# Engine instructions as carriers for register-valued waits, and an unrolled top-k scan that writes its result tables directly

A Trainium2 kernel in raw Bass, reviewed for correctness before it was run.

## The reference

~~~python
import numpy as np
import jax
import jax.numpy as jnp
def _softmax(x, axis=-1):
    return jax.nn.softmax(x, axis=axis)
def _gelu(x):
    return jax.nn.gelu(x, approximate=True)
def _silu(x):
    return jax.nn.silu(x)
def _sigmoid(x):
    return jax.nn.sigmoid(x)
def _layernorm(x, axis=-1, eps=1e-05):
    m = jnp.mean(x, axis=axis, keepdims=True)
    v = jnp.var(x, axis=axis, keepdims=True)
    return (x - m) / jnp.sqrt(v + eps)
def _scatter_add(tgt, idx, src, axis=0):
    return tgt.at[idx].add(src)
def _segment_sum(src, seg, n):
    return jax.ops.segment_sum(src, seg, n)
kernel_name = 'mk_adj_preln_d4_adj_r2_f5057c'
def setup_inputs(seed: int=0):
    np.random.seed(seed)
    _w = jnp.asarray
    def _rec_inputs():
        import jax
        import jax.numpy as jnp
        _gk = jax.random.key(seed)
        x = -0.0005207 + 1.001 * jax.random.normal(jax.random.fold_in(_gk, 1), (4096, 128), jnp.float32)
        _w = (1.0 + jnp.arange(4096, dtype=jnp.float32)) ** (-0.5)
        _w = _w / _w.mean()
        _pij = jnp.clip(0.000976562 * _w[:, None] * _w[None, :], 0.0, 1.0)
        _a = jax.random.uniform(jax.random.fold_in(_gk, 2), (4096, 4096)) < _pij
        _a = jnp.logical_or(_a, jnp.eye(4096, dtype=bool))
        _af = _a.astype(jnp.float32)
        _af = _af * jax.random.uniform(jax.random.fold_in(_gk, 3), (4096, 4096), jnp.float32, 0.05, 1)
        adj = _af
        return (x, adj)
    x, adj = _rec_inputs()
    def _L0_gnn_setup():
        import jax, jax.numpy as jnp
        import numpy as np
        IN_DIM = 128
        OUT_DIM = 128
        N = 8192
        key = jax.random.key(seed)
        k_x, k_adj, k_w, k_b = jax.random.split(key, 4)
        x = jax.random.normal(k_x, (N, IN_DIM), dtype=jnp.float32)
        adj = jax.random.uniform(k_adj, (N, N), dtype=jnp.float32)
        bound = 1.0 / np.sqrt(2 * IN_DIM)
        W = jax.random.uniform(k_w, (OUT_DIM, 2 * IN_DIM), dtype=jnp.float32, minval=-bound, maxval=bound)
        b = jax.random.uniform(k_b, (OUT_DIM,), dtype=jnp.float32, minval=-bound, maxval=bound)
        return {'x': x, 'adj': adj, 'W': W, 'b': b}
    _L0_gnn_all = _L0_gnn_setup()
    _L0_gnn_in = {k: v for k, v in _L0_gnn_all.items() if k in ('W', 'b')}
    del _L0_gnn_all
    def _L1_gnn_setup():
        import jax, jax.numpy as jnp
        import numpy as np
        EPS = 1e-12
        key = jax.random.key(seed)
        k1, k2, k3, k4 = jax.random.split(key, 4)
        N, F_IN, F_OUT = (4096, 128, 128)
        x = jax.random.normal(k1, (N, F_IN), dtype=jnp.float32)
        adj = jax.random.uniform(k2, (N, N), dtype=jnp.float32)
        gain = float(np.sqrt(2.0))
        limit = gain * float(np.sqrt(6.0 / (F_IN + F_OUT)))
        W = jax.random.uniform(k3, (F_OUT, F_IN), dtype=jnp.float32, minval=-limit, maxval=limit)
        b = jax.random.uniform(k4, (F_OUT,), dtype=jnp.float32, minval=-1.0 / np.sqrt(F_IN), maxval=1.0 / np.sqrt(F_IN))
        return {'x': x, 'adj': adj, 'W': W, 'b': b}
    _L1_gnn_all = _L1_gnn_setup()
    _L1_gnn_in = {k: v for k, v in _L1_gnn_all.items() if k in ('W', 'b')}
    del _L1_gnn_all
    def _L2_gnn_setup():
        import jax, jax.numpy as jnp
        import numpy as np
        N, DIM = (8192, 128)
        def _gru_cell(x, h, W_ih, W_hh, b_ih, b_hh):
            gi = x @ W_ih.T + b_ih
            gh = h @ W_hh.T + b_hh
            i_r, i_z, i_n = jnp.split(gi, 3, axis=-1)
            h_r, h_z, h_n = jnp.split(gh, 3, axis=-1)
            r = jax.nn.sigmoid(i_r + h_r)
            z = jax.nn.sigmoid(i_z + h_z)
            n = jnp.tanh(i_n + r * h_n)
            return (1.0 - z) * n + z * h
        key = jax.random.key(seed)
        ks = jax.random.split(key, 8)
        states = jax.random.normal(ks[0], (N, DIM), dtype=jnp.float32)
        adj = jax.random.uniform(ks[1], (N, N), dtype=jnp.float32)
        s = 1.0 / np.sqrt(DIM)
        W_msg = jax.random.uniform(ks[2], (DIM, DIM), minval=-s, maxval=s, dtype=jnp.float32)
        b_msg = jax.random.uniform(ks[3], (DIM,), minval=-s, maxval=s, dtype=jnp.float32)
        W_ih = jax.random.uniform(ks[4], (3 * DIM, DIM), minval=-s, maxval=s, dtype=jnp.float32)
        W_hh = jax.random.uniform(ks[5], (3 * DIM, DIM), minval=-s, maxval=s, dtype=jnp.float32)
        b_ih = jax.random.uniform(ks[6], (3 * DIM,), minval=-s, maxval=s, dtype=jnp.float32)
        b_hh = jax.random.uniform(ks[7], (3 * DIM,), minval=-s, maxval=s, dtype=jnp.float32)
        return {'states': states, 'adj': adj, 'W_msg': W_msg, 'b_msg': b_msg, 'W_ih': W_ih, 'W_hh': W_hh, 'b_ih': b_ih, 'b_hh': b_hh}
    _L2_gnn_all = _L2_gnn_setup()
    _L2_gnn_in = {k: v for k, v in _L2_gnn_all.items() if k in ('W_msg', 'b_msg', 'W_ih', 'W_hh', 'b_ih', 'b_hh')}
    del _L2_gnn_all
    def _L3_gnn_setup():
        import jax, jax.numpy as jnp
        import numpy as np
        def _lap_mul(A, x):
            d = 1.0 / jnp.sqrt(jnp.sum(A, axis=-1))
            return d[:, None] * (A @ (d[:, None] * x))
        key = jax.random.key(seed)
        k1, k2, k3, k4, k5, k6 = jax.random.split(key, 6)
        N, D_IN, D_OUT = (2048, 128, 128)
        x = jax.random.normal(k1, (N, D_IN), dtype=jnp.float32)
        A = jax.random.uniform(k2, (N, N), dtype=jnp.float32)
        s1 = 1.0 / np.sqrt(D_IN)
        W1 = jax.random.uniform(k3, (D_IN, D_OUT), minval=-s1, maxval=s1, dtype=jnp.float32)
        b1 = jax.random.uniform(k4, (D_OUT,), minval=-s1, maxval=s1, dtype=jnp.float32)
        W2 = jax.random.uniform(k5, (D_IN, D_OUT), minval=-s1, maxval=s1, dtype=jnp.float32)
        b2 = jax.random.uniform(k6, (D_OUT,), minval=-s1, maxval=s1, dtype=jnp.float32)
        return {'x': x, 'A': A, 'W1': W1, 'b1': b1, 'W2': W2, 'b2': b2, 'sigma': 1, 'k': 4}
    _L3_gnn_all = _L3_gnn_setup()
    _L3_gnn_in = {k: v for k, v in _L3_gnn_all.items() if k in ('W1', 'b1', 'W2', 'b2')}
    del _L3_gnn_all
    return {'x': x, 'adj': adj, 'L0_gnn_W': _L0_gnn_in['W'], 'L0_gnn_b': _L0_gnn_in['b'], 'L1_gnn_W': _L1_gnn_in['W'], 'L1_gnn_b': _L1_gnn_in['b'], 'L2_gnn_W_msg': _L2_gnn_in['W_msg'], 'L2_gnn_b_msg': _L2_gnn_in['b_msg'], 'L2_gnn_W_ih': _L2_gnn_in['W_ih'], 'L2_gnn_W_hh': _L2_gnn_in['W_hh'], 'L2_gnn_b_ih': _L2_gnn_in['b_ih'], 'L2_gnn_b_hh': _L2_gnn_in['b_hh'], 'L3_gnn_W1': _L3_gnn_in['W1'], 'L3_gnn_b1': _L3_gnn_in['b1'], 'L3_gnn_W2': _L3_gnn_in['W2'], 'L3_gnn_b2': _L3_gnn_in['b2']}
def reference(x, adj, L0_gnn_W, L0_gnn_b, L1_gnn_W, L1_gnn_b, L2_gnn_W_msg, L2_gnn_b_msg, L2_gnn_W_ih, L2_gnn_W_hh, L2_gnn_b_ih, L2_gnn_b_hh, L3_gnn_W1, L3_gnn_b1, L3_gnn_W2, L3_gnn_b2):
    import jax
    import jax.numpy as jnp
    def _L0_gnn_ref(x, adj, W, b):
        import jax, jax.numpy as jnp
        import numpy as np
        IN_DIM = 128
        OUT_DIM = 128
        N = 8192
        h_N = jnp.matmul(adj, x)
        h_cat = jnp.concatenate([x, h_N], axis=-1)
        out = jnp.maximum(jnp.einsum('nd,od->no', h_cat, W) + b, 0.0)
        return out
    def _L1_gnn_ref(x, adj, W, b):
        import jax, jax.numpy as jnp
        import numpy as np
        EPS = 1e-12
        N = adj.shape[0]
        a = adj + jnp.eye(N, dtype=adj.dtype)
        dinv = jax.lax.rsqrt(jnp.sum(a, axis=-1))
        a = a * dinv[:, None] * dinv[None, :]
        h = a @ x
        h = h @ W.T + b
        norm = jnp.linalg.norm(h, axis=1, keepdims=True)
        return h / jnp.maximum(norm, EPS)
    def _L2_gnn_ref(states, adj, W_msg, b_msg, W_ih, W_hh, b_ih, b_hh):
        import jax, jax.numpy as jnp
        import numpy as np
        N, DIM = (8192, 128)
        def _gru_cell(x, h, W_ih, W_hh, b_ih, b_hh):
            gi = x @ W_ih.T + b_ih
            gh = h @ W_hh.T + b_hh
            i_r, i_z, i_n = jnp.split(gi, 3, axis=-1)
            h_r, h_z, h_n = jnp.split(gh, 3, axis=-1)
            r = jax.nn.sigmoid(i_r + h_r)
            z = jax.nn.sigmoid(i_z + h_z)
            n = jnp.tanh(i_n + r * h_n)
            return (1.0 - z) * n + z * h
        agg = adj @ states
        msg = jax.nn.relu(agg @ W_msg.T + b_msg)
        return _gru_cell(msg, states, W_ih, W_hh, b_ih, b_hh)
    def _L3_gnn_ref(x, A, W1, b1, W2, b2, sigma, k):
        import jax, jax.numpy as jnp
        import numpy as np
        def _lap_mul(A, x):
            d = 1.0 / jnp.sqrt(jnp.sum(A, axis=-1))
            return d[:, None] * (A @ (d[:, None] * x))
        z = _lap_mul(A, x) @ W1 + b1
        z = jax.nn.leaky_relu(z, negative_slope=0.1)
        sq = jnp.sum(z * z, axis=-1)
        d2 = sq[:, None] + sq[None, :] - 2.0 * (z @ z.T)
        d2 = jnp.maximum(d2, 0.0)
        S = jnp.sqrt(d2 + 1e-10)
        S = jnp.exp(-S / (2.0 * sigma))
        order = jnp.argsort(-S, axis=-1)
        ranks = jnp.argsort(order, axis=-1)
        S = jnp.where(ranks < k, S, 0.0)
        A2 = S + A
        out = _lap_mul(A2, x) @ W2 + b2
        return out
    h = jnp.maximum(_layernorm(x, axis=-1), 0.0)
    x = x + _L0_gnn_ref(h, adj, L0_gnn_W, L0_gnn_b)
    h = jnp.maximum(_layernorm(x, axis=-1), 0.0)
    x = x + _L1_gnn_ref(h, adj, L1_gnn_W, L1_gnn_b)
    h = jnp.maximum(_layernorm(x, axis=-1), 0.0)
    x = x + _L2_gnn_ref(h, adj, L2_gnn_W_msg, L2_gnn_b_msg, L2_gnn_W_ih, L2_gnn_W_hh, L2_gnn_b_ih, L2_gnn_b_hh)
    h = jnp.maximum(_layernorm(x, axis=-1), 0.0)
    x = x + _L3_gnn_ref(h, adj, L3_gnn_W1, L3_gnn_b1, L3_gnn_W2, L3_gnn_b2, 1, 4)
    return x
_drawn_inputs = setup_inputs
def setup_inputs(seed=0):
    import zlib
    import numpy as np
    out = dict(_drawn_inputs(seed))
    spreads = {}
    factors = {'L1_gnn_b': 7.298,
     'L2_gnn_b_msg': 6.082,
     'L2_gnn_b_ih': 2.765,
     'L2_gnn_b_hh': 4.309,
     'L3_gnn_b1': 2.743}
    for name, (base, spread) in spreads.items():
        noise = np.random.default_rng([zlib.crc32(name.encode()), seed]).standard_normal(out[name].shape)
        drawn = base * np.exp(spread * noise) if base else spread * noise
        out[name] = jnp.asarray(drawn.astype(out[name].dtype))
    for name, factor in factors.items():
        out[name] = (out[name] * factor).astype(out[name].dtype)
    return out
~~~

## The kernel before

This version passed the check below.

~~~python
import concourse.bass as bass
from concourse import mybir
from contextlib import ExitStack
P = 128
N = 4096
BLK = 512
TPB = BLK // P
NB = N // BLK
NT = N // P
LAYERS = 5
SLOTS = 4
STREAMED = NB - 1
TOPK = 4
GSLOTS = 4
(IDENT, W_SELF, W_NEIGH, W_L1, W_MSG, W_IR, W_IZ, W_IN, W_HR, W_HZ, W_HN, W_LAP1, W_LAP2,
 ROW_L1, ROW_LAP1, ROW_LAP2) = range(16)
(C_L0, C_MSG, C_IR, C_IZ, C_IN, C_HR, C_HZ, C_HN) = range(8)
PACK = 16 * P + 8
class Steps:
    def __init__(self, eng, sem):
        self.eng, self.sem, self.base, self.n = eng, sem, 0, 0
    def add(self, ins):
        ins.then_inc(self.sem, 1)
        self.n += 1
    def value(self):
        return self.base + self.n
    def settle(self):
        self.eng.wait_ge(self.sem, self.value())
    def turn(self, base):
        self.base, self.n = base, 0
def streamed(m):
    return (m - 1) % SLOTS, (m - 1) // SLOTS
USES = [sum(1 for m in range(1, NB) if streamed(m)[0] == s) for s in range(SLOTS)]
def loaded_value(q, m):
    s, u = streamed(m)
    return 16 * (USES[s] * q + u + 1)
def previous_use(q, m):
    s, u = streamed(m)
    if u:
        return STREAMED * q + m - SLOTS
    return STREAMED * (q - 1) + 1 + s + SLOTS * (USES[s] - 1)
def gnn_stack(nc, x_in, at_in, pack_in, scaled_rows, out):
    fp32, bf16, u32 = mybir.dt.float32, mybir.dt.bfloat16, mybir.dt.uint32
    ALU, ACT = mybir.AluOpType, mybir.ActivationFunctionType
    ctx = ExitStack()
    with ctx:
        def sb(name, shape, dt=fp32):
            return ctx.enter_context(nc.sbuf_tensor(name, shape, dt))
        def sem(name):
            return ctx.enter_context(nc.semaphore(name))
        X = sb("X", [P, NB, TPB, P])
        G_even = sb("G_even", [P, NB, TPB, P])
        G_odd = sb("G_odd", [P, NB, TPB, P])
        G_last = sb("G_last", [P, NB, TPB, P])
        HT = sb("HT", [P, NB, BLK])
        resident = sb("resident", [P, NB, TPB, BLK])
        ring = sb("ring", [P, SLOTS, TPB, BLK])
        pack = sb("pack", [P, PACK])
        colsum = sb("colsum", [P, TPB, BLK])
        rows_T = sb("rows_T", [P, BLK])
        gate_z = colsum[:, 2, :]
        cand = colsum[:, 3, :]
        nat = sb("nat", [P, TPB, P])
        hn = sb("hn", [P, TPB, P])
        gate_r = hn[:, :, :].rearrange("p t f -> p (t f)")
        hTs = sb("hTs", [P, BLK])
        stats = sb("stats", [P, TPB, 6])
        meanvar = sb("meanvar", [P, TPB, 2])
        std = sb("std", [P, TPB])
        rstd = sb("rstd", [P, TPB])
        degree = sb("degree", [P, NB, TPB])
        deg_pair = sb("deg_pair", [P, 2, TPB])
        deg_root = sb("deg_root", [P, 2, TPB])
        inv_root = sb("inv_root", [P, NB, 2, TPB])
        ssum = sb("ssum", [P, TPB])
        norm = sb("norm", [P, TPB])
        neg_sq = sb("neg_sq", [P, NT])
        sq_aug = colsum[0:3, :, :].bitcast(bf16).rearrange("p t (b n) -> p (t b) n", n=BLK)
        part_hi = sb("part_hi", [3, BLK], bf16)
        part_mid = sb("part_mid", [3, BLK], bf16)
        rest = sb("rest", [3, BLK])
        mixed = sb("mixed", [3, BLK])
        ones3 = sb("ones3", [3, P], bf16)
        halves = sb("halves", [P, 3])
        ones = sb("ones", [P, 1])
        eps_ln = sb("eps_ln", [P, 1])
        eps_d2 = sb("eps_d2", [P, 1])
        gate_bias = sb("gate_bias", [P, 2])
        best = rows_T[:, 0:NT * 8].rearrange("p (t e) -> p t e", e=8)
        best_at = sb("best_at", [P, NT, 8], u32)
        found = sb("found", [P, 2, 8])
        found_at = sb("found_at", [P, 2, 8], u32)
        picks = sb("picks", [P, GSLOTS, TOPK], u32)
        simil = sb("simil", [P, NT, TOPK])
        deg2 = sb("deg2", [P, NT])
        root2 = sb("root2", [P, NT])
        d2inv = sb("d2inv", [P, NT])
        ps = ctx.enter_context(nc.psum_tensor("ps", [P, 8, BLK], fp32))
        TB, GB, AUX = 2, 3, 4
        scores = [G_even, G_odd]
        landing = G_odd[:, :, :, :]
        near = G_even
        w = lambda i: pack[:, i * P:(i + 1) * P]
        col = lambda i: pack[:, 16 * P + i:16 * P + i + 1]
        ident = w(IDENT)
        flat = lambda t, b: t[:, b, :, :].rearrange("p t f -> p (t f)")
        pack_loaded, consts_set = sem("pack_loaded"), sem("consts_set")
        x_loaded = [sem(f"x_loaded{b}") for b in range(NB)]
        res_loaded = sem("res_loaded")
        at_loaded = [sem(f"at_loaded{s}") for s in range(SLOTS)]
        used, summed = sem("used"), sem("summed")
        res_summed = sem("res_summed")
        acc_full, rowsT_ready, nat_full = sem("acc_full"), sem("rowsT_ready"), sem("nat_full")
        stats_ready, std_ready, hn_ready = sem("stats_ready"), sem("std_ready"), sem("hn_ready")
        hT_full, hTs_ready, g_full, g_ready = sem("hT_full"), sem("hTs_ready"), sem("g_full"), sem("g_ready")
        raw_full, raw_ready = sem("raw_full"), sem("raw_ready")
        colsum_ready, degree_full = sem("colsum_ready"), sem("degree_full")
        pair_ready, root_ready, inv_ready = sem("pair_ready"), sem("root_ready"), sem("inv_ready")
        v_ready, ss_ready, ssmax_ready, norm_ready = sem("v_ready"), sem("ss_ready"), sem("ssmax_ready"), sem("norm_ready")
        gates_full, rz_ready, t_ready, n_ready, u_ready = (
            sem("gates_full"), sem("rz_ready"), sem("t_ready"), sem("n_ready"), sem("u_ready"))
        z_ready, zT_full, z2_ready, sqrow_full, aug_ready = (
            sem("z_ready"), sem("zT_full"), sem("z2_ready"), sem("sqrow_full"), sem("aug_ready"))
        ztile_ready, half_full, half_out, scanned = sem("ztile_ready"), sem("half_full"), sem("half_out"), sem("scanned")
        negsq_ready = sem("negsq_ready")
        clamp_ready, dist_ready, simil_ready, deg2_ready, root2_ready = (
            sem("clamp_ready"), sem("dist_ready"), sem("simil_ready"), sem("deg2_ready"), sem("root2_ready"))
        last_ready, rows_stored = sem("last_ready"), sem("rows_stored")
        gathered = [sem(f"gathered{s}") for s in range(GSLOTS)]
        filed = sem("filed")
        picks_ready = sem("picks_ready")
        weighted, x_final, out_stored = sem("weighted"), sem("x_final"), sem("out_stored")
        bias_ready, dve_step, act_step = sem("bias_ready"), sem("dve_step"), sem("act_step")
        carrier = {}
        def hold(eng, semaphore, value):
            eng.wait_ge(semaphore, value)
            if not isinstance(value, int):
                eng.reg_add(carrier[eng.engine], carrier[eng.engine], 1)
        block = ctx.enter_context(nc.Block())
        @block.sync
        def _(sp):
            sp.dma_start(pack[:, :], pack_in).then_inc(pack_loaded, 16)
            for b in range(NB):
                sp.dma_start(X[:, b, :, :], x_in[:, b, :, :]).then_inc(x_loaded[b], 16)
            def load_block(q, first):
                if first:
                    if not isinstance(q, int):
                        sp.wait_ge(res_loaded, q * 16)
                    sp.dma_start(resident[:, q, :, :], at_in[q, 0, :, :, :]).then_inc(res_loaded, 16)
                for m in range(1, NB):
                    s, _u = streamed(m)
                    free = previous_use(q, m)
                    if not isinstance(free, int) or free > 0:
                        sp.wait_ge(used, free)
                        if first:
                            sp.wait_ge(summed, free)
                    sp.dma_start(ring[:, s, :, :], at_in[q % NB, m, :, :, :]).then_inc(at_loaded[s], 16)
            load_block(0, True)
            with sp.Fori(1, NB) as q:
                load_block(q, True)
            sp.wait_ge(summed, STREAMED * NB)
            with sp.Fori(NB, LAYERS * NB) as q:
                load_block(q, False)
        @block.tensor
        def _(pe):
            mm = nc.tensor.matmul
            def main_block(p, b, after):
                q = NB * p + b
                G = (G_even, G_odd, G_even, G_odd, G_last)[p]
                acc = ps[:, b % 2, :]
                if p or not isinstance(b, int):
                    pe.wait_ge(rowsT_ready, q - 1)
                if p == 0:
                    if isinstance(b, int):
                        pe.wait_ge(hTs_ready, 1)
                    mm(acc, w(W_SELF), HT[:, b, :], start=True, stop=False)
                for m in range(NB):
                    if isinstance(b, int):
                        if p < 4:
                            pe.wait_ge(g_ready, NB * p + m + 1)
                        elif m == 0:
                            pe.wait_ge(last_ready, 1)
                    if m == 0:
                        if p == 0:
                            pe.wait_ge(res_loaded, 16 * (b + 1))
                        src = resident[:, b, :, :]
                    else:
                        s, _u = streamed(m)
                        pe.wait_ge(at_loaded[s], loaded_value(q, m))
                        src = ring[:, s, :, :]
                    for k in range(TPB if m else TPB - 1):
                        last = mm(acc, G[:, m, k, :], src[:, k, :],
                                  start=(p > 0 and m == 0 and k == 0), stop=False)
                    if m:
                        last.then_inc(used, 1)
                    if m == NB - 1:
                        mm(acc, G[:, 0, TPB - 1, :], resident[:, b, TPB - 1, :],
                           start=False, stop=True).then_inc(acc_full, 1)
                    if m in after:
                        after[m]()
            def to_natural(p, b):
                q = NB * p + b
                if p == 2:
                    pe.wait_ge(u_ready, b + 1)
                    src = cand
                else:
                    pe.wait_ge(rowsT_ready, q + 1)
                    src = rows_T
                if p == 3 and not (isinstance(b, int) and b == 0):
                    pe.wait_ge(z2_ready, b)
                elif p == 4:
                    if not (isinstance(b, int) and b == 0):
                        pe.wait_ge(x_final, b)
                else:
                    pe.wait_ge(hTs_ready, q + NB)
                for n in range(TPB):
                    last = nc.tensor.transpose(ps[:, TB, n * P:(n + 1) * P], src[:, n * P:(n + 1) * P], ident)
                last.then_inc(nat_full, 1)
            def h_transposes(h):
                pe.wait_ge(hn_ready, h + 1)
                if not (isinstance(h, int) and h == 0):
                    pe.wait_ge(hTs_ready, h)
                for n in range(TPB):
                    last = nc.tensor.transpose(ps[:, TB, n * P:(n + 1) * P], hn[:, n, :], ident)
                last.then_inc(hT_full, 1)
            def operand(h, weight, raw=None):
                pe.wait_ge(hTs_ready, h + 1)
                if not (isinstance(h, int) and h == 0):
                    pe.wait_ge(g_ready, h)
                for n in range(TPB):
                    last = mm(ps[:, GB, n * P:(n + 1) * P], hTs[:, n * P:(n + 1) * P], w(weight),
                              start=True, stop=True)
                last.then_inc(g_full, 1)
                if raw is not None:
                    for n in range(TPB):
                        last = mm(ps[:, AUX, n * P:(n + 1) * P], hTs[:, n * P:(n + 1) * P], w(raw),
                                  start=True, stop=True)
                    last.then_inc(raw_full, 1)
            def degree_sums(b):
                pe.wait_ge(colsum_ready, b + 1)
                if not (isinstance(b, int) and b == 0):
                    pe.wait_ge(pair_ready, b)
                for n in range(TPB):
                    last = mm(ps[:, AUX, n:n + 1], colsum[:, 0, n * P:(n + 1) * P], ones[:, :],
                              start=True, stop=True)
                last.then_inc(degree_full, 1)
            def gates(b):
                pe.wait_ge(rowsT_ready, 2 * NB + b + 1)
                if isinstance(b, int) and b == 0:
                    pe.wait_ge(pair_ready, NB)
                else:
                    pe.wait_ge(raw_ready, b)
                for n, (wi, wh) in enumerate(((W_IR, W_HR), (W_IZ, W_HZ))):
                    mm(ps[:, AUX + n, :], w(wi), rows_T[:, :], start=True, stop=False)
                    mm(ps[:, AUX + n, :], w(wh), HT[:, b, :], start=False, stop=True)
                mm(ps[:, AUX + 2, :], w(W_IN), rows_T[:, :], start=True, stop=True)
                mm(ps[:, AUX + 3, :], w(W_HN), HT[:, b, :], start=True, stop=True).then_inc(gates_full, 1)
            def z_transposes(b):
                pe.wait_ge(z_ready, b + 1)
                for n in range(TPB):
                    last = nc.tensor.transpose(ps[:, TB, n * P:(n + 1) * P], nat[:, n, :], ident)
                last.then_inc(zT_full, 1)
            def square_row(b):
                pe.wait_ge(z2_ready, b + 1)
                if isinstance(b, int) and b == 0:
                    pe.wait_ge(g_ready, 4 * NB)
                else:
                    pe.wait_ge(aug_ready, b)
                mm(ps[0:3, GB, :], halves[:, :], hTs[:, :], start=True, stop=True).then_inc(sqrow_full, 1)
            def epilogue(p, b):
                h = NB * (p + 1) + b
                if p == 0:
                    return {0: lambda: (degree_sums(b), to_natural(p, b)), 3: lambda: h_transposes(h),
                            5: lambda: operand(h, W_L1)}
                if p == 1:
                    return {0: lambda: to_natural(p, b), 4: lambda: h_transposes(h),
                            5: lambda: operand(h, W_MSG)}
                if p == 2:
                    return {0: lambda: gates(b), 2: lambda: to_natural(p, b), 4: lambda: h_transposes(h),
                            5: lambda: operand(h, W_LAP1, W_LAP2)}
                if p == 3:
                    return {0: lambda: to_natural(p, b), 2: lambda: z_transposes(b), 4: lambda: square_row(b)}
                return {0: lambda: to_natural(p, b)}
            def finish(p, b):
                for step in epilogue(p, b).values():
                    step()
            pe.wait_ge(pack_loaded, 16)
            pe.wait_ge(consts_set, 1)
            for b in range(NB):
                h_transposes(b)
                operand(b, W_NEIGH)
            for p in range(4):
                main_block(p, 0, epilogue(p - 1, NB - 1) if p else {})
                with pe.Fori(1, NB) as b:
                    main_block(p, b, epilogue(p, b - 1))
            finish(3, NB - 1)
            pe.wait_ge(aug_ready, NB)
            def pair_rows(t, odd):
                pe.wait_ge(ztile_ready, t + 1)
                zt = (gate_r, hTs)[odd][:, 0:P]
                for half in range(2):
                    if not (isinstance(t, int) and t == 0):
                        pe.wait_ge(half_out, 2 * t + half - 1)
                    for c in range(4 * half, 4 * half + 4):
                        mm(ps[:, c, :], zt, HT[:, c, :], start=True, stop=False)
                        last = mm(ps[:, c, :], ones3[:, :], sq_aug[:, c, :], start=False, stop=True)
                    last.then_inc(half_full, 1)
            pair_rows(0, 0)
            pair_rows(1, 1)
            with pe.Fori(1, NT // 2) as pair:
                t = 2 * pair
                pair_rows(t, 0)
                pair_rows(t + 1, 1)
            pe.wait_ge(half_out, 2 * NT)
            main_block(4, 0, {})
            with pe.Fori(1, NB) as b:
                main_block(4, b, epilogue(4, b - 1))
            finish(4, NB - 1)
        @block.scalar
        def _(act):
            def f(out_ap, in_ap, func, **k):
                return nc.scalar.activation(out_ap, in_ap, func, **k)
            def copy_out(p, b):
                q = NB * p + b
                act.wait_ge(acc_full, q + 1)
                if p or not isinstance(b, int):
                    act.wait_ge(nat_full, q)
                if p == 0:
                    ins = f(rows_T[:, :], ps[:, b % 2, :], ACT.Relu, bias=col(C_L0))
                elif p == 2:
                    ins = f(rows_T[:, :], ps[:, b % 2, :], ACT.Relu, bias=col(C_MSG))
                else:
                    ins = f(rows_T[:, :], ps[:, b % 2, :], ACT.Copy)
                ins.then_inc(rowsT_ready, 1)
            def make_h(h, b, p):
                act.wait_ge(stats_ready, h + 1)
                f(std[:, :], meanvar[:, :, 1], ACT.Sqrt, bias=eps_ln[:, :]).then_inc(std_ready, 1)
                act.wait_ge(hT_full, h + 1)
                if p in (0, 2):
                    f(HT[:, b, :], ps[:, TB, :], ACT.Relu)
                f(hTs[:, :], ps[:, TB, :], ACT.Relu).then_inc(hTs_ready, 1)
                act.wait_ge(g_full, h + 1)
                G = (G_even, G_odd, G_even, G_odd)[p]
                if p in (0, 2):
                    f(flat(G, b), ps[:, GB, :], ACT.Copy).then_inc(g_ready, 1)
                else:
                    if p == 1:
                        hold(act, inv_ready, b + 1)
                    for n in range(TPB):
                        last = f(G[:, b, n, :], ps[:, GB, n * P:(n + 1) * P], ACT.Copy,
                                 scale=inv_root[:, b, 1 if p == 1 else 0, n:n + 1])
                    last.then_inc(g_ready, 1)
                if p == 3:
                    act.wait_ge(raw_full, b + 1)
                    f(flat(G_last, b), ps[:, AUX, :], ACT.Copy).then_inc(raw_ready, 1)
            def epilogue(p, b):
                h = NB * (p + 1) + b
                copy_out(p, b)
                if p == 0:
                    act.wait_ge(pair_ready, b + 1)
                    f(deg_root[:, :, :], deg_pair[:, :, :], ACT.Sqrt).then_inc(root_ready, 1)
                if p == 1:
                    act.wait_ge(v_ready, b + 1)
                    for n in range(TPB):
                        last = f(gate_r[:, n * P:(n + 1) * P], nat[:, n, :], ACT.Square,
                                 accum_out=ssum[:, n:n + 1])
                    last.then_inc(ss_ready, 1)
                    act.wait_ge(ssmax_ready, b + 1)
                    f(norm[:, :], ssum[:, :], ACT.Sqrt).then_inc(norm_ready, 1)
                if p == 2:
                    act.wait_ge(gates_full, b + 1)
                    act.wait_ge(bias_ready, 1)
                    f(gate_r[:, :], ps[:, AUX, :], ACT.Sigmoid, bias=gate_bias[:, 0:1])
                    f(gate_z[:, :], ps[:, AUX + 1, :], ACT.Sigmoid, bias=gate_bias[:, 1:2]).then_inc(rz_ready, 1)
                    act.wait_ge(t_ready, b + 1)
                    f(hTs[:, :], cand[:, :], ACT.Tanh, bias=col(C_IN)).then_inc(n_ready, 1)
                if p == 3:
                    act.wait_ge(z_ready, b + 1)
                    for n in range(TPB):
                        last = f(gate_r[:, n * P:(n + 1) * P], nat[:, n, :], ACT.Square,
                                 accum_out=neg_sq[:, bass.ds(b * TPB + n, 1)])
                    act.wait_ge(zT_full, b + 1)
                    f(HT[:, b, :], ps[:, TB, :], ACT.Copy)
                    f(hTs[:, :], ps[:, TB, :], ACT.Square).then_inc(z2_ready, 1)
                    return
                if p < 3:
                    make_h(h, b, p + 1)
            carrier[act.engine] = act.alloc_register("carrier")
            act.reg_mov(carrier[act.engine], 0)
            act.wait_ge(pack_loaded, 16)
            act.wait_ge(consts_set, 1)
            for b in range(NB):
                make_h(b, b, 0)
            for p in range(4):
                epilogue(p, 0)
                with act.Fori(1, NB) as b:
                    epilogue(p, b)
            act.wait_ge(negsq_ready, 1)
            act.wait_ge(aug_ready, NB)
            def stage_tile(t, odd):
                if isinstance(t, int) and t < 2:
                    act.wait_ge(z2_ready, NB)
                else:
                    act.wait_ge(half_full, 2 * t - 2)
                f((gate_r, hTs)[odd][:, 0:P], HT[:, :, :].rearrange("p b (t n) -> p (b t) n", n=P)[:, t, :],
                  ACT.Copy).then_inc(ztile_ready, 1)
            def pair_out(t, odd):
                if not (isinstance(t, int) and t < 2):
                    act.wait_ge(scanned, t - 1)
                for half in range(2):
                    hold(act, half_full, 2 * t + half + 1)
                    f(scores[odd][:, 4 * half:4 * half + 4, :, :].rearrange("p b t f -> p (b t f)"),
                      ps[:, 4 * half:4 * half + 4, :].rearrange("p c n -> p (c n)"), ACT.Identity,
                      scale=2.0, bias=neg_sq[:, bass.ds(t, 1)]).then_inc(half_out, 1)
            stage_tile(0, 0)
            stage_tile(1, 1)
            def two_tiles(t):
                for odd in range(2):
                    pair_out(t + odd, odd)
                    stage_tile(t + odd + 2, odd)
            two_tiles(0)
            with act.Fori(1, NT // 2 - 1) as pair:
                two_tiles(2 * pair)
            pair_out(NT - 2, 0)
            pair_out(NT - 1, 1)
            act.wait_ge(clamp_ready, 1)
            f(simil[:, :, :], simil[:, :, :], ACT.Sqrt, scale=-1.0, bias=eps_d2[:, :]).then_inc(dist_ready, 1)
            act.wait_ge(dist_ready, 1)
            f(simil[:, :, :], simil[:, :, :], ACT.Exp, scale=-0.5).then_inc(simil_ready, 1)
            act.wait_ge(deg2_ready, 1)
            f(root2[:, :], deg2[:, :], ACT.Sqrt).then_inc(root2_ready, 1)
            def last_block(b):
                copy_out(4, b)
                act.wait_ge(x_final, b + 1)
                act.dma_start(out[b, :, :, :], X[:, b, :, :]).then_inc(out_stored, 16)
            last_block(0)
            with act.Fori(1, NB) as b:
                last_block(b)
            act.wait_ge(out_stored, 16 * NB)
        @block.vector
        def _(dve):
            v = nc.vector
            own = Steps(dve, dve_step)
            def rows_of(t, b):
                return flat(t, b)
            def layernorm(h, b):
                for n in range(TPB):
                    last = v.bn_stats(stats[:, n, :], X[:, b, n, :])
                own.add(last)
                hold(dve, dve_step, own.value())
                for n in range(TPB):
                    last = v.bn_aggr(meanvar[:, n, :], stats[:, n, :])
                last.then_inc(stats_ready, 1)
                dve.wait_ge(std_ready, h + 1)
                own.add(v.reciprocal(rstd[:, :], std[:, :]))
                own.settle()
                if not (isinstance(h, int) and h == 0):
                    dve.wait_ge(hT_full, h)
                for n in range(TPB):
                    last = v.tensor_scalar(hn[:, n, :], X[:, b, n, :], meanvar[:, n, 0:1], rstd[:, n:n + 1],
                                           ALU.subtract, ALU.mult)
                last.then_inc(hn_ready, 1)
            def sum_pieces(b, after):
                if not (isinstance(b, int) and b == 0):
                    dve.wait_ge(degree_full, b)
                dve.wait_ge(res_loaded, 16 * (b + 1))
                last = v.tensor_copy(colsum[:, :, :], resident[:, b, :, :])
                own.add(last)
                for m in range(NB):
                    if m:
                        s, _u = streamed(m)
                        dve.wait_ge(at_loaded[s], loaded_value(b, m))
                        if m == 1:
                            own.settle()
                        else:
                            dve.wait_ge(summed, STREAMED * b + m - 1)
                        v.tensor_tensor(colsum[:, :, :], colsum[:, :, :], ring[:, s, :, :],
                                        ALU.add).then_inc(summed, 1)
                    if m in after:
                        after[m]()
                dve.wait_ge(summed, STREAMED * (b + 1))
                own.add(v.tensor_tensor(colsum[:, 0:2, :], colsum[:, 0:2, :], colsum[:, 2:4, :], ALU.add))
                own.settle()
                v.tensor_tensor(colsum[:, 0, :], colsum[:, 0, :], colsum[:, 1, :],
                                ALU.add).then_inc(colsum_ready, 1)
            def degrees(b):
                dve.wait_ge(degree_full, b + 1)
                if not (isinstance(b, int) and b == 0):
                    dve.wait_ge(root_ready, b)
                v.tensor_copy(degree[:, b, :], ps[:, AUX, 0:TPB])
                v.tensor_copy(deg_pair[:, 0, :], ps[:, AUX, 0:TPB])
                v.tensor_scalar(deg_pair[:, 1, :], ps[:, AUX, 0:TPB], 1.0, None, ALU.add).then_inc(pair_ready, 1)
                dve.wait_ge(root_ready, b + 1)
                v.reciprocal(inv_root[:, b, :, :], deg_root[:, :, :]).then_inc(inv_ready, 1)
            def add_rows(p, b):
                dve.wait_ge(nat_full, NB * p + b + 1)
                own.add(v.tensor_tensor(rows_of(X, b), rows_of(X, b), ps[:, TB, :], ALU.add))
                hold(dve, dve_step, own.value())
            def l1_rows(b):
                q = NB + b
                dve.wait_ge(nat_full, q + 1)
                own.add(v.tensor_tensor(nat[:, :, :].rearrange("p t f -> p (t f)"), rows_of(G_odd, b),
                                        ps[:, TB, :], ALU.add))
                own.settle()
                for n in range(TPB):
                    last = v.scalar_tensor_tensor(nat[:, n, :], nat[:, n, :], inv_root[:, b, 1, n:n + 1],
                                                  w(ROW_L1), ALU.mult, ALU.add)
                last.then_inc(v_ready, 1)
                dve.wait_ge(ss_ready, b + 1)
                v.tensor_scalar(ssum[:, :], ssum[:, :], 1e-24, None, ALU.max).then_inc(ssmax_ready, 1)
                dve.wait_ge(norm_ready, b + 1)
                own.add(v.reciprocal(rstd[:, :], norm[:, :]))
                own.settle()
                for n in range(TPB):
                    last = v.scalar_tensor_tensor(X[:, b, n, :], nat[:, n, :], rstd[:, n:n + 1], X[:, b, n, :],
                                                  ALU.mult, ALU.add)
                own.add(last)
                hold(dve, dve_step, own.value())
            def gru(b):
                dve.wait_ge(rz_ready, b + 1)
                own.add(v.scalar_tensor_tensor(cand[:, :], ps[:, AUX + 3, :], col(C_HN), gate_r[:, :],
                                               ALU.add, ALU.mult))
                own.settle()
                v.tensor_tensor(cand[:, :], cand[:, :], ps[:, AUX + 2, :], ALU.add).then_inc(t_ready, 1)
                dve.wait_ge(n_ready, b + 1)
                own.add(v.tensor_tensor(cand[:, :], HT[:, b, :], hTs[:, :], ALU.subtract))
                own.settle()
                own.add(v.tensor_tensor(cand[:, :], cand[:, :], gate_z[:, :], ALU.mult))
                own.settle()
                v.tensor_tensor(cand[:, :], cand[:, :], hTs[:, :], ALU.add).then_inc(u_ready, 1)
            def lap_rows(b):
                dve.wait_ge(nat_full, 3 * NB + b + 1)
                for n in range(TPB):
                    last = v.scalar_tensor_tensor(nat[:, n, :], ps[:, TB, n * P:(n + 1) * P],
                                                  inv_root[:, b, 0, n:n + 1], w(ROW_LAP1), ALU.mult, ALU.add)
                own.add(last)
                own.settle()
                z = nat[:, :, :].rearrange("p t f -> p (t f)")
                v.scalar_tensor_tensor(z, z, 0.1, z, ALU.mult, ALU.max).then_inc(z_ready, 1)
                dve.wait_ge(sqrow_full, b + 1)
                row = ps[0:3, GB, :]
                own.add(v.tensor_copy(part_hi[:, :], row))
                own.settle()
                own.add(v.tensor_tensor(rest[:, :], row, part_hi[:, :], ALU.subtract))
                own.settle()
                own.add(v.tensor_copy(part_mid[:, :], rest[:, :]))
                own.settle()
                own.add(v.tensor_tensor(rest[:, :], rest[:, :], part_mid[:, :], ALU.subtract))
                own.add(v.tensor_scalar(mixed[:, :], part_hi[:, :], pack[0:3, 0:1], None, ALU.mult))
                own.settle()
                own.add(v.scalar_tensor_tensor(mixed[:, :], part_mid[:, :], pack[0:3, 1:2], mixed[:, :],
                                               ALU.mult, ALU.add))
                own.settle()
                v.scalar_tensor_tensor(sq_aug[:, b, :], rest[:, :], pack[0:3, 2:3], mixed[:, :],
                                       ALU.mult, ALU.add).then_inc(aug_ready, 1)
            def epilogue(p, b):
                h = NB * (p + 1) + b
                if p == 1:
                    l1_rows(b)
                elif p == 2:
                    gru(b)
                    add_rows(p, b)
                elif p == 3:
                    lap_rows(b)
                if p in (1, 2):
                    layernorm(h, b)
            def first_steps(b):
                return {0: lambda: degrees(b), 1: lambda: add_rows(0, b), 2: lambda: layernorm(NB + b, b)}
            carrier[dve.engine] = dve.alloc_register("carrier")
            dve.reg_mov(carrier[dve.engine], 0)
            dve.wait_ge(pack_loaded, 16)
            v.tensor_tensor(gate_bias[:, :], pack[:, 16 * P + C_IR:16 * P + C_IR + 2],
                            pack[:, 16 * P + C_HR:16 * P + C_HR + 2], ALU.add).then_inc(bias_ready, 1)
            for b in range(NB):
                dve.wait_ge(x_loaded[b], 16)
                layernorm(b, b)
            sum_pieces(0, {})
            at, per = own.base + own.n, SUM_STEPS
            with dve.Fori(1, NB) as b:
                own.turn(at + (b - 1) * per)
                sum_pieces(b, first_steps(b - 1))
                assert own.n == per, own.n
            own.turn(at + (NB - 1) * per)
            for step in first_steps(NB - 1).values():
                step()
            for p in range(1, 4):
                epilogue(p, 0)
                at, per = own.base + own.n, EPI_STEPS[p]
                with dve.Fori(1, NB) as b:
                    own.turn(at + (b - 1) * per)
                    epilogue(p, b)
                    assert own.n == per, (p, own.n)
                own.turn(at + (NB - 1) * per)
            dve.wait_ge(z2_ready, NB)
            v.tensor_scalar(neg_sq[:, :], neg_sq[:, :], -1.0, None, ALU.mult).then_inc(negsq_ready, 1)
            def scan(t, odd):
                hold(dve, half_out, 2 * t + 2)
                row = scores[odd][:, :, :, :].rearrange("p b t f -> p (b t f)")
                if not (isinstance(t, int) and t < 2):
                    hold(dve, filed, t - 1)
                own.add(v.max(found[:, odd, :], row))
                hold(dve, dve_step, own.value())
                v.max_index(found_at[:, odd, :], found[:, odd, :], row).then_inc(scanned, 1)
            at = own.base + own.n
            own.turn(at)
            scan(0, 0)
            scan(1, 1)
            with dve.Fori(1, NT // 2) as pair:
                t = 2 * pair
                own.turn(at + t)
                scan(t + 0, 0)
                scan(t + 1, 1)
            own.turn(at + NT)
            dve.wait_ge(filed, NT)
            v.tensor_scalar(simil[:, :, :], best[:, :, 0:TOPK], 0.0, None, ALU.min).then_inc(clamp_ready, 1)
            dve.wait_ge(simil_ready, 1)
            own.add(v.reduce_sum(deg2[:, :], simil[:, :, :], axis=mybir.AxisListType.X))
            own.settle()
            v.tensor_tensor(deg2[:, :], deg2[:, :], degree[:, :, :].rearrange("p b t -> p (b t)"),
                            ALU.add).then_inc(deg2_ready, 1)
            dve.wait_ge(root2_ready, 1)
            own.add(v.reciprocal(d2inv[:, :], root2[:, :]))
            own.settle()
            for t in range(NT):
                last = v.tensor_scalar(G_last[:, t // TPB, t % TPB, :], G_last[:, t // TPB, t % TPB, :],
                                       d2inv[:, t:t + 1], None, ALU.mult)
            last.then_inc(last_ready, 1)
            def weigh(b, k):
                dve.wait_ge(gathered[k], 16 * TOPK * (b + 1))
                slot, dst, t = landing[:, k, :, :], near[:, b, k, :], b * TPB + k
                own.add(v.tensor_scalar(dst, slot[:, 0, :], simil[:, t, 0:1], None, ALU.mult))
                for r in range(1, TOPK):
                    own.settle()
                    ins = v.scalar_tensor_tensor(dst, slot[:, r, :], simil[:, t, r:r + 1], dst,
                                                 ALU.mult, ALU.add)
                    if r < TOPK - 1:
                        own.add(ins)
                ins.then_inc(weighted, 1)
            def last_rows(b):
                for k in range(TPB):
                    weigh(b, k)
                dve.wait_ge(weighted, TPB * b + TPB)
                dve.wait_ge(nat_full, 4 * NB + b + 1)
                own.add(v.tensor_tensor(nat[:, :, :].rearrange("p t f -> p (t f)"), rows_of(near, b),
                                        ps[:, TB, :], ALU.add))
                own.settle()
                for n in range(TPB):
                    last = v.scalar_tensor_tensor(nat[:, n, :], nat[:, n, :],
                                                  d2inv[:, bass.ds(b * TPB + n, 1)],
                                                  w(ROW_LAP2), ALU.mult, ALU.add)
                own.add(last)
                own.settle()
                v.tensor_tensor(rows_of(X, b), rows_of(X, b), nat[:, :, :].rearrange("p t f -> p (t f)"),
                                ALU.add).then_inc(x_final, 1)
            last_rows(0)
            at, per = own.base + own.n, LAST_STEPS
            with dve.Fori(1, NB) as b:
                own.turn(at + (b - 1) * per)
                last_rows(b)
                assert own.n == per, own.n
        @block.gpsimd
        def _(pool):
            g = nc.gpsimd
            carrier[pool.engine] = pool.alloc_register("carrier")
            pool.reg_mov(carrier[pool.engine], 0)
            g.memset(ones3[:, :], 1.0)
            g.memset(halves[:, :], -0.5)
            g.memset(ones[:, :], 1.0)
            g.memset(eps_ln[:, :], 1e-5)
            g.memset(eps_d2[:, :], 1e-10).then_inc(consts_set, 1)
            def file_tile(t, odd):
                pool.wait_ge(scanned, t + 1)
                g.tensor_copy(best[:, t, :], found[:, odd, :])
                g.tensor_copy(best_at[:, t, :], found_at[:, odd, :]).then_inc(filed, 1)
            with pool.Fori(0, NT // 2) as pair:
                file_tile(2 * pair, 0)
                file_tile(2 * pair + 1, 1)
            pool.wait_ge(last_ready, 1)
            pool.dma_start(scaled_rows.rearrange("(b t p) f -> p (b t) f", t=TPB, p=P),
                           G_last.rearrange("p b t f -> p (b t) f")).then_inc(rows_stored, 16)
            pool.wait_ge(rows_stored, 16)
            def gather(t, k):
                if not (isinstance(t, int) and t < GSLOTS):
                    pool.wait_ge(weighted, t - GSLOTS + 1)
                g.tensor_copy(picks[:, k, :], best_at[:, t, 0:TOPK]).then_inc(picks_ready, 1)
                hold(pool, picks_ready, t + 1)
                for r in range(TOPK):
                    pool.indirect_dma_start(
                        out=landing[:, k, r, :], out_offset=None, in_=scaled_rows,
                        in_offset=bass.IndirectOffsetOnAxis(ap=picks[:, k, r:r + 1], axis=0),
                    ).then_inc(gathered[k], 16)
            for k in range(GSLOTS):
                gather(k, k)
            with pool.Fori(1, NT // GSLOTS) as turn:
                for k in range(GSLOTS):
                    gather(GSLOTS * turn + k, k)
SUM_STEPS = 5
EPI_STEPS = {1: 5, 2: 6, 3: 7}
LAST_STEPS = 14
def kernel(**inputs):
    import numpy as np
    import concourse.bacc as bacc
    from concourse.bass_utils import run_bass_kernel_spmd
    fp32 = mybir.dt.float32
    get = lambda n: np.asarray(inputs[n])
    x = np.ascontiguousarray(get("x").reshape(NB, TPB, P, P).transpose(2, 0, 1, 3))
    at = np.ascontiguousarray(get("adj").reshape(NB, BLK, NB, TPB, P).transpose(0, 2, 4, 3, 1))
    w0, w1, wm = get("L0_gnn_W"), get("L1_gnn_W"), get("L2_gnn_W_msg")
    wi, wh = get("L2_gnn_W_ih"), get("L2_gnn_W_hh")
    bi, bh = get("L2_gnn_b_ih").reshape(3, P), get("L2_gnn_b_hh").reshape(3, P)
    mats = [np.eye(P, dtype=np.float32), w0[:, :P].T, w0[:, P:].T, w1.T, wm.T]
    mats += [wi[g * P:(g + 1) * P].T for g in range(3)] + [wh[g * P:(g + 1) * P].T for g in range(3)]
    mats += [get("L3_gnn_W1"), get("L3_gnn_W2")]
    mats += [np.broadcast_to(get(n), (P, P)) for n in ("L1_gnn_b", "L3_gnn_b1", "L3_gnn_b2")]
    cols = [get("L0_gnn_b"), get("L2_gnn_b_msg"), bi[0], bi[1], bi[2], bh[0], bh[1], bh[2]]
    pack = np.ascontiguousarray(np.concatenate(mats + [c.reshape(P, 1) for c in cols], axis=1))
    nc = bacc.Bacc("TRN2", target_bir_lowering=False, num_devices=1, dynamic_dma_scratch_size=8192)
    arrays = {"x_rows": x, "adj_t": at, "packed": pack}
    aps = [nc.dram_tensor(n, a.shape, fp32, kind="ExternalInput").ap() for n, a in arrays.items()]
    scaled_rows = nc.dram_tensor("scaled_rows", (N, P), fp32, kind="Internal").ap()
    out = nc.dram_tensor("out_rows", (NB, P, TPB, P), fp32, kind="ExternalOutput").ap()
    gnn_stack(nc, *aps, scaled_rows, out)
    r = run_bass_kernel_spmd(nc, [arrays], core_ids=[0])
    got = r.results[0]["out_rows"]
    return np.ascontiguousarray(got.transpose(0, 2, 1, 3)).reshape(N, P)
~~~

## The change

The kernel runs four stacked GNN layers on one core with hand-written semaphores, and the last layer picks the four nearest rows with `max` and `max_index`. This version drops the staging buffers `found` and `found_at` and the GPSIMD copy pass: the 32 scans are unrolled in Python, so each writes `best[:, t, :]` and `best_at[:, t, :]` at a fixed address. `hold` no longer bumps a register after a register-valued wait. It issues a one-column instruction into a private `spare` slot on the waiting engine, and that instruction carries the wait.

~~~diff
--- before.py
+++ after.py
@@ -87,10 +87,8 @@
         eps_d2 = sb("eps_d2", [P, 1])
         gate_bias = sb("gate_bias", [P, 2])
         best = rows_T[:, 0:NT * 8].rearrange("p (t e) -> p t e", e=8)
         best_at = sb("best_at", [P, NT, 8], u32)
-        found = sb("found", [P, 2, 8])
-        found_at = sb("found_at", [P, 2, 8], u32)
         picks = sb("picks", [P, GSLOTS, TOPK], u32)
         simil = sb("simil", [P, NT, TOPK])
         deg2 = sb("deg2", [P, NT])
         root2 = sb("root2", [P, NT])
@@ -126,17 +124,26 @@
         clamp_ready, dist_ready, simil_ready, deg2_ready, root2_ready = (
             sem("clamp_ready"), sem("dist_ready"), sem("simil_ready"), sem("deg2_ready"), sem("root2_ready"))
         last_ready, rows_stored = sem("last_ready"), sem("rows_stored")
         gathered = [sem(f"gathered{s}") for s in range(GSLOTS)]
-        filed = sem("filed")
         picks_ready = sem("picks_ready")
         weighted, x_final, out_stored = sem("weighted"), sem("x_final"), sem("out_stored")
         bias_ready, dve_step, act_step = sem("bias_ready"), sem("dve_step"), sem("act_step")
-        carrier = {}
+        SPARES = 8
+        spare = sb("spare", [P, 3 * SPARES])
+        holds = [0]
         def hold(eng, semaphore, value):
             eng.wait_ge(semaphore, value)
-            if not isinstance(value, int):
-                eng.reg_add(carrier[eng.engine], carrier[eng.engine], 1)
+            if isinstance(value, int):
+                return
+            holds[0] += 1
+            at = lambda e: spare[:, e * SPARES + holds[0] % SPARES:e * SPARES + holds[0] % SPARES + 1]
+            if eng is nc.vector:
+                nc.vector.memset(at(0), 0.0)
+            elif eng is nc.scalar:
+                nc.scalar.activation(at(1), ones[:, :], ACT.Copy)
+            else:
+                nc.gpsimd.tensor_tensor(at(2), ones[:, :], ones[:, :], ALU.add)
         block = ctx.enter_context(nc.Block())
         @block.sync
         def _(sp):
             sp.dma_start(pack[:, :], pack_in).then_inc(pack_loaded, 16)
@@ -384,10 +391,8 @@
                     f(hTs[:, :], ps[:, TB, :], ACT.Square).then_inc(z2_ready, 1)
                     return
                 if p < 3:
                     make_h(h, b, p + 1)
-            carrier[act.engine] = act.alloc_register("carrier")
-            act.reg_mov(carrier[act.engine], 0)
             act.wait_ge(pack_loaded, 16)
             act.wait_ge(consts_set, 1)
             for b in range(NB):
                 make_h(b, b, 0)
@@ -565,10 +570,8 @@
                 if p in (1, 2):
                     layernorm(h, b)
             def first_steps(b):
                 return {0: lambda: degrees(b), 1: lambda: add_rows(0, b), 2: lambda: layernorm(NB + b, b)}
-            carrier[dve.engine] = dve.alloc_register("carrier")
-            dve.reg_mov(carrier[dve.engine], 0)
             dve.wait_ge(pack_loaded, 16)
             v.tensor_tensor(gate_bias[:, :], pack[:, 16 * P + C_IR:16 * P + C_IR + 2],
                             pack[:, 16 * P + C_HR:16 * P + C_HR + 2], ALU.add).then_inc(bias_ready, 1)
             for b in range(NB):
@@ -593,26 +596,16 @@
                 own.turn(at + (NB - 1) * per)
             dve.wait_ge(z2_ready, NB)
             v.tensor_scalar(neg_sq[:, :], neg_sq[:, :], -1.0, None, ALU.mult).then_inc(negsq_ready, 1)
             def scan(t, odd):
-                hold(dve, half_out, 2 * t + 2)
+                dve.wait_ge(half_out, 2 * t + 2)
                 row = scores[odd][:, :, :, :].rearrange("p b t f -> p (b t f)")
-                if not (isinstance(t, int) and t < 2):
-                    hold(dve, filed, t - 1)
-                own.add(v.max(found[:, odd, :], row))
-                hold(dve, dve_step, own.value())
-                v.max_index(found_at[:, odd, :], found[:, odd, :], row).then_inc(scanned, 1)
-            at = own.base + own.n
-            own.turn(at)
-            scan(0, 0)
-            scan(1, 1)
-            with dve.Fori(1, NT // 2) as pair:
-                t = 2 * pair
-                own.turn(at + t)
-                scan(t + 0, 0)
-                scan(t + 1, 1)
-            own.turn(at + NT)
-            dve.wait_ge(filed, NT)
+                own.add(v.max(best[:, t, :], row))
+                own.settle()
+                v.max_index(best_at[:, t, :], best[:, t, :], row).then_inc(scanned, 1)
+            for t in range(NT):
+                scan(t, t % 2)
+            dve.wait_ge(scanned, NT)
             v.tensor_scalar(simil[:, :, :], best[:, :, 0:TOPK], 0.0, None, ALU.min).then_inc(clamp_ready, 1)
             dve.wait_ge(simil_ready, 1)
             own.add(v.reduce_sum(deg2[:, :], simil[:, :, :], axis=mybir.AxisListType.X))
             own.settle()
@@ -660,22 +653,13 @@
                 assert own.n == per, own.n
         @block.gpsimd
         def _(pool):
             g = nc.gpsimd
-            carrier[pool.engine] = pool.alloc_register("carrier")
-            pool.reg_mov(carrier[pool.engine], 0)
             g.memset(ones3[:, :], 1.0)
             g.memset(halves[:, :], -0.5)
             g.memset(ones[:, :], 1.0)
             g.memset(eps_ln[:, :], 1e-5)
             g.memset(eps_d2[:, :], 1e-10).then_inc(consts_set, 1)
-            def file_tile(t, odd):
-                pool.wait_ge(scanned, t + 1)
-                g.tensor_copy(best[:, t, :], found[:, odd, :])
-                g.tensor_copy(best_at[:, t, :], found_at[:, odd, :]).then_inc(filed, 1)
-            with pool.Fori(0, NT // 2) as pair:
-                file_tile(2 * pair, 0)
-                file_tile(2 * pair + 1, 1)
             pool.wait_ge(last_ready, 1)
             pool.dma_start(scaled_rows.rearrange("(b t p) f -> p (b t) f", t=TPB, p=P),
                            G_last.rearrange("p b t f -> p (b t) f")).then_inc(rows_stored, 16)
             pool.wait_ge(rows_stored, 16)
~~~

## The check

The check is the build for the chip, then a run in the instruction-level simulator with its race detector on. The run must end, and the outputs must be finite and agree with the reference within bounds. The ways it can end:

A. it passes
B. a data race: two accesses to the same memory (SBUF, PSUM or DRAM) that nothing orders, a PSUM bank conflict among them
C. a semaphore race: a wait that different increments can meet, or an increment or clear that is not ordered with a wait and can change what the wait sees
D. deadlock or hang: instructions wait on each other for ever, whether the build finds the cycle, the simulator stops, or the run times out
E. NaN or inf turns up in an output or on the way
F. wrong values: finite, but they differ from the reference by more than the check allows
G. a read of memory that was never written or still holds another tile's data, or an access out of bounds
H. the build refuses the kernel: no space, an operand or instruction that the hardware rules do not allow, or a check of the builder such as low-precision accumulation
I. the chip stops the program with an error

## The review, before the run

**Top-k tables.** `best` aliases `rows_T[:, 0:256]`, and DVE now writes it instead of Pool.
- Earlier use: PE's last read of `rows_T` in layer 3 is `to_natural(3, 7)`. DVE waits for its `nat_full` in `lap_rows(7)`, so the first scan comes after it.
- Inside a scan: `own.add(v.max(best[:, t, :], row))`, then `own.settle()`, then `max_index`. The same-engine read-after-write is covered by a completion wait.
- After the scans: `dve.wait_ge(scanned, NT)` precedes the clamp that reads `best`. It also covers the scans' reads of `G_even` before `weigh` overwrites it as `near`.
- Later overwrite: `copy_out(4, 0)` on ACT follows `clamp_ready`, so `rows_T` is free by then.
- Pool reads `best_at` and lands gathers in `G_odd` only after `last_ready`, which DVE raises after all scans.

**Score buffers.** ACT writes tile t after `act.wait_ge(scanned, t - 1)`, so scans 0 to t-2 are done. Tile t-2 is the previous owner of that parity. DVE waits `half_out >= 2t + 2`. Totals are 64 for `half_out` and 32 for `scanned`, matching `2 * NT` and `NT`. Removing `filed` takes an edge away and creates no cycle.

**`dve_step` arithmetic.** After the p=3 loop `own.turn` leaves an integer base. The scans add 32 in straight line, so every wait there is an integer and needs no `hold`. `hold` adds nothing to `own`, so `SUM_STEPS`, `EPI_STEPS` and `LAST_STEPS` still match.

**`spare` slots.** Each engine has its own eight columns, and nothing reads them. The remaining hazard is a write over an earlier write on the next trip.
- Counting sites in trace order gives ACT holds 1 to 5, DVE 6 to 11 and Pool 12 to 15. No two sites on one engine share a slot.
- DVE: after each memset a later `own.add` is waited on within the same trip, for example the `rstd` reciprocal and its `settle`.
- ACT in `pair_out`: `scanned >= t - 1` implies `half_out` of tile t-2, which ACT raised after that tile's carriers.
- ACT in `make_h`: the `g_full` wait implies the previous trip's `g_ready`, which is raised after the earlier carrier.
- Pool: the next slot's `picks_ready` wait covers the earlier `tensor_tensor`.

**Reads of `ones`.** ACT waits for `consts_set` at the start. Pool's first looped `hold` follows `last_ready`, which depends on ACT having passed that wait. No carrier reads unwritten bytes.

**Ordering through a carrier.** The carrier sits in its engine's queue ahead of the consumer, so `bn_stats`, `bn_aggr` and the scaled activations cannot start before the wait is met. Unlike a register op, it is an engine instruction.

The thinnest case is Pool: `hold(pool, picks_ready, t + 1)` is followed by four `indirect_dma_start` calls that read `picks`. These are software-generated descriptors, which by the Trainium skill's DMA page are built on the Pool cores, so queue order should hold. In the integer case, the DMAs for r = 1 to 3 already rely on queue order behind the first one.

**Least trusted line.** `if eng is nc.vector:` needs the block's argument to be the same object as the attribute. If it is not, every ACT and DVE carrier falls to the GPSIMD branch and is emitted from the wrong block. The old code keyed on `eng.engine` and gives no evidence either way. A related doubt is whether a DVE memset accepts a register-valued wait. Other plain engine instructions here already do, such as `copy_out` and the Pool `tensor_copy`.

**Space and numerics.** `found` and `found_at` took 128 bytes per partition and `spare` takes 96, so the fit does not worsen. No arithmetic on real data changes, and the carriers use only a memset, a Copy and an add.

Chances: A 0.73, B 0.08, C 0.02, D 0.04, E 0.01, F 0.03, G 0.01, H 0.07, I 0.01.

Forecast: A

## The result

The version passed the check.

## An earlier try

An earlier version of this change failed with a data race:

~~~text
RaceCondition: Single-core race (core 0)
WRITE(spare) without proper synchronization with prior op WRITE(spare) which is Activation instruction #336, but this WRITE is only synchronized with Activation instructions through #334.
Prior Instruction I-1811 : ACT Activation wait:S[half_full]>=R[Activation_tmp_1808] out=[dt.float32@spare_set+1:[[4, 128], [1, 1]]] in=[dt.float32@ones_set:[[1, 128], [1, 1]], 0, 1, 0] func=ActivationFunctionType.Copy 
Current Instruction I-1820 : ACT Activation wait:S[half_full]>=R[Activation_tmp_1817] out=[dt.float32@spare_set+1:[[4, 128], [1, 1]]] in=[dt.float32@ones_set:[[1, 128], [1, 1]], 0, 1, 0] func=ActivationFunctionType.Copy 
~~~

From that version to this one:

~~~diff
--- before.py
+++ after.py
@@ -128,17 +128,21 @@
         picks_ready = sem("picks_ready")
         weighted, x_final, out_stored = sem("weighted"), sem("x_final"), sem("out_stored")
         bias_ready, dve_step, act_step = sem("bias_ready"), sem("dve_step"), sem("act_step")
-        spare = sb("spare", [P, 4])
+        SPARES = 8
+        spare = sb("spare", [P, 3 * SPARES])
+        holds = [0]
         def hold(eng, semaphore, value):
             eng.wait_ge(semaphore, value)
             if isinstance(value, int):
                 return
+            holds[0] += 1
+            at = lambda e: spare[:, e * SPARES + holds[0] % SPARES:e * SPARES + holds[0] % SPARES + 1]
             if eng is nc.vector:
-                nc.vector.memset(spare[:, 0:1], 0.0)
+                nc.vector.memset(at(0), 0.0)
             elif eng is nc.scalar:
-                nc.scalar.activation(spare[:, 1:2], ones[:, :], ACT.Copy)
+                nc.scalar.activation(at(1), ones[:, :], ACT.Copy)
             else:
-                nc.gpsimd.tensor_tensor(spare[:, 2:3], ones[:, :], ones[:, :], ALU.add)
+                nc.gpsimd.tensor_tensor(at(2), ones[:, :], ones[:, :], ALU.add)
         block = ctx.enter_context(nc.Block())
         @block.sync
         def _(sp):
~~~

## Which parts matter

Each of these was run through the same check:

- the change without its part at lines 130 to 130 (from `filed = sem("filed")`) of the kernel before: passed the check

## Why

The version holds because every carrier now writes a column that no unfinished carrier can still be writing. The unrolled scans keep the orders that the readers of `best` and `best_at` had from the removed copy pass.

**The carrier columns.** The earlier try gave all ACT carriers the single column `spare[:, 1:2]` and failed with write over write.
- The failing trip can be counted. The opening `make_h` calls issue 32 ACT instructions.
- Layers p = 0 to 3 issue 71 (seven of them carriers), 80, 88 and 56, which makes 327.
- `stage_tile(0, 0)` and `stage_tile(1, 1)` are #328 and #329. `two_tiles(0)` is #330 to #335, with the second half of tile 1 at #334.
- So #336, the prior write, is the first-half carrier of tile 2, on the first trip of the loop. The next carrier is #338, that tile's second half.

At that point the wait on `half_full` proves little about ACT. PE raised it after `pe.wait_ge(half_out, 2 * t + half - 1)`, which is `half_out` ≥ 4 here and reaches #334. That is exactly the "only synchronized with Activation instructions through #334" of the message.

**Why eight columns are enough.** `holds[0] % SPARES` gives each traced site its own slot. ACT has sites 1 to 5, DVE 6 to 11 and Pool 12 to 15, and each engine has its own eight columns. The two halves of a tile therefore no longer meet.

A site meets itself one trip later, and each time something stands between:
- ACT in `pair_out`: `act.wait_ge(scanned, t - 1)` means scan t-2 ended. That scan waited for `half_out`, which ACT raised after both carriers of tile t-2.
- ACT in `make_h`: `g_full` of this trip follows PE's wait for `g_ready` of the trip before.
- DVE: `own.settle()` after the `rstd` reciprocal follows the carriers of `add_rows` or `l1_rows` and of `layernorm`.
- Pool: the next `picks_ready` wait follows the earlier `tensor_tensor`.

A `SPARES` of 1 would give the carriers columns 0, 1 and 2, the same as in the earlier try that raced. More than eight sites of one engine in one loop body would reuse a slot within a trip; that was not run.

**The result tables.** `best` lies over `rows_T`. The first scan follows `lap_rows(7)`, which waited for the `nat_full` of PE's last read of `rows_T` in that layer.
- Between `v.max` and `v.max_index` stands `own.settle()`. Without it the second instruction would read `best[:, t, :]` on the same engine with nothing ordering it.
- `dve.wait_ge(scanned, NT)` replaces `dve.wait_ge(filed, NT)` ahead of the clamp.
- Pool reads `best_at` only after `last_ready`, which DVE raises after that wait.

**The numbers.** The scans use Python integers, so they need no `hold`. They add 32 to `dve_step` in straight line, and the next loop starts from `own.base + own.n`. `scanned` still ends at 32 and `half_out` at 64.

**What the part run shows.** The version that keeps `filed = sem("filed")` also passed, so dropping that unused semaphore has no bearing on the check.

**What is not settled.** No run shows whether the carriers are needed where bare register waits might do. Nor does one show whether two to seven columns per engine would pass, or what the change does to speed.

## On a chip

The order of the four `indirect_dma_start` calls behind the Pool carrier rests on the code and a simulator pass. The Trainium skill's "GPSIMD Engine Reference" says that consecutive Pool instructions are not a barrier between the Q7 cores, so a chip run would have to confirm that the `picks_ready` wait on the carrier holds back descriptor generation that reads `picks`. No chip run is shown.

## The review in hindsight

The forecast was right. The deciding step was "Counting sites in trace order gives ACT holds 1 to 5, DVE 6 to 11 and Pool 12 to 15. No two sites on one engine share a slot", together with the check of each slot against its next trip. The earlier try raced between two sites of one trip, which the distinct slots close; the argument through `scanned >= t - 1` closes the same site on the next trip.

The line named as least trusted, `if eng is nc.vector:`, was a fair doubt from the code alone. The earlier try's message answers part of it: it prints an ACT instruction that writes `spare` at column 1 and itself carries the wait on `half_full`, so the ACT branch was taken. For DVE the message says nothing.

The review closes the same-trip case by distinct slots without showing what those slots protect against. Working out how far `half_full` orders ACT against itself would have shown that two adjacent carriers are unordered, and so that the slot count carries the weight.

## What to carry to other kernels

A dummy memset, activation or `tensor_tensor` added to carry a wait is still a write, and two of them into one place on ACT, DVE or Pool need ordering even on one engine with nobody reading the result. A wait on another engine's semaphore orders an engine against its own past only as far as that other engine had waited, directly or through further engines, so trace that number. When slots rotate by a trace-time counter, count the sites per engine against the slots, then check each site against itself one trip later.
